# A change to a kernel

A Trainium2 kernel in raw Bass. Each change is traced through the code before it is run; then its result is given, and at the end why.

## The inputs

From the reference program:

~~~python
kernel_name = 'mk_vit_tower_postln_d4_tok_img768_r4_bf567a'
~~~

The reference program's inputs, by name, type and shape:

~~~text
x: float32 [16, 3, 96, 96]
L0_tok_W: float32 [192, 768]
L0_tok_b: float32 [192]
L0_tok_cls_tok: float32 [1, 1, 192]
L0_tok_pos_emb: float32 [1, 37, 192]
L0_attn_W_attn: float32 [192, 576]
L0_attn_b_attn: float32 [576]
L0_attn_W_proj: float32 [192, 192]
L0_attn_b_proj: float32 [192]
L0_ffn_slot_params: float32 [192, 8, 4]
L0_ffn_scale: float32 []
L0_ffn_W_down: float32 [8, 192, 24]
L0_ffn_b_down: float32 [8, 24]
L0_ffn_W_up: float32 [8, 24, 192]
L0_ffn_b_up: float32 [8, 192]
L1_attn_Wq: float32 [192, 192]
L1_attn_bq: float32 [192]
L1_attn_Wk: float32 [192, 192]
L1_attn_bk: float32 [192]
L1_attn_Wv: float32 [192, 192]
L1_attn_bv: float32 [192]
L1_attn_Wp: float32 [192, 192]
L1_attn_bp: float32 [192]
L1_ffn_Wr: float32 [192, 8]
L1_ffn_w1: float32 [8, 192, 768]
L1_ffn_w3: float32 [8, 192, 768]
L1_ffn_w2: float32 [8, 768, 192]
L1_ffn_s1: float32 [192, 768]
L1_ffn_s3: float32 [192, 768]
L1_ffn_s2: float32 [768, 192]
L2_attn_qkv_w: float32 [576, 192]
L2_attn_qkv_b: float32 [576]
L2_attn_out_w: float32 [192, 192]
L2_attn_out_b: float32 [192]
L2_attn_rel_pos_emb: float32 [33, 16]
L2_ffn_Wr: float32 [192, 8]
L2_ffn_br: float32 [8]
L2_ffn_Wgu: float32 [8, 192, 384]
L2_ffn_bgu: float32 [8, 384]
L2_ffn_Wd: float32 [8, 192, 192]
L2_ffn_bd: float32 [8, 192]
L3_attn_w_qkv: float32 [576, 192]
L3_ffn_gate_w: float32 [16, 192]
L3_ffn_w1: float32 [16, 512, 192]
L3_ffn_w2: float32 [16, 192, 512]
L3_ffn_w3: float32 [16, 512, 192]
L3_ffn_sw1: float32 [1024, 192]
L3_ffn_sw2: float32 [192, 1024]
L3_ffn_sw3: float32 [1024, 192]
~~~

## The kernel

This version passes the check below. Parts that the changes do not touch are left out, as marked.

~~~python
from contextlib import ExitStack
import numpy as np
import concourse.bass as bass
from concourse import mybir
F32 = mybir.dt.float32
BF16 = mybir.dt.bfloat16
F16 = mybir.dt.float16
ACT = mybir.ActivationFunctionType
ALU = mybir.AluOpType
AX = mybir.AxisListType
B, T, D, H = 16, 37, 192, 12
HD = D // H
# ... lines 13 to 16 left out
HALF = N // 2
G, GH = 4, 3
GK, GD = GH * T, GH * HD
SECOND = 64
SR = SECOND + T
BANK = 512
SPLIT = 256.0
# ... lines 24 to 33 left out
FFN = {1: (6, 8, 6, 128, 1), 2: (0, 8, 2, 96, 2), 3: (8, 16, 4, 128, 1)}
# ... lines 35 to 44 left out
def attention_names(layer):
    kinds = ("q", "qs", "k", "ks") if layer == 1 else ("q", "k")
    return [f"att{layer}_w{n}" for n in kinds + ("v",)] + [f"att{layer}_{n}" for n in ("bias", "wp", "bv", "bp")]
# ... lines 48 to 59 left out
def patch_embedding(nc, I, h, held, const, raw):
    with ExitStack() as ctx:
# ... lines 62 to 74 left out
        product = sem("tok_product_ready")
        done = sem("tok_done")
        with nc.Block() as block:
# ... lines 78 to 90 left out
            def _(pe):
                for k in range(KC):
                    pe.wait_ge(loaded[k], 32)
                    for j in range(NP):
                        mm = pe.matmul(acc[:, j, 0:D], lhsT=x[:, k, j * PT:(j + 1) * PT], rhs=w[:, k, :],
                                       start=(k == 0), stop=(k == KC - 1))
                        if k == KC - 1:
                            mm.then_inc(product, 1)
# ... lines 99 to 110 left out
            def _(dve):
# ... lines 112 to 114 left out
                for j in range(NP):
                    dve.wait_ge(product, j + 1)
                    dve.tensor_tensor(h[:, j, :], acc[:, j, 0:D], pos[:, :], ALU.add).then_inc(done, 1)
def to_feature_major(nc, src, dst, ident, tag):
    with ExitStack() as ctx:
        sb, ps, sem = alloc(nc, ctx)
        tp = ps(tag + "_tp", [C, 4, BANK])
        ready = sem(tag + "_tp_ready")
        copied = sem(tag + "_tp_copied")
        with nc.Block() as block:
            @block.tensor
            def _(pe):
                for half in range(2):
                    turn_half(pe, src, tp, half, ident, ready)
            @block.scalar
            def _(act):
                for half in range(2):
                    keep_half(act, tp, dst, half, ready, copied)
def turn_half(pe, src, tp, half, ident, ready):
    for c in range(2):
# ... lines 135 to 137 left out
        mm.then_inc(ready, 1)
def keep_half(act, tp, dst, half, ready, copied):
    for c in range(2):
        act.wait_ge(ready, 2 * half + c + 1)
# ... lines 142 to 154 left out
    for half in range(2):
# ... lines 156 to 167 left out
    for half in range(2):
# ... lines 169 to 203 left out
def norm_to_feature_major(nc, h, dst, const, tag, split=None):
    ident = const["ident"]
    with ExitStack() as ctx:
# ... lines 207 to 209 left out
        ready = sem(tag + "_tp_ready")
# ... lines 211 to 220 left out
        with nc.Block() as block:
            @block.tensor
            def _(pe):
                for half in range(2):
                    pe.wait_ge(n.normalised, (half + 1) * (NP // 2))
                    turn_half(pe, h, tp, half, ident, ready)
# ... lines 227 to 237 left out
            def _(act):
                for half in range(2):
# ... lines 240 to 246 left out
                    keep_half(act, tp, dst, half, ready, copied)
# ... lines 248 to 268 left out
def attention(nc, I, layer, h, hT, const, held):
# ... lines 270 to 273 left out
    with ExitStack() as ctx:
        sb, ps, sem = alloc(nc, ctx)
        w = {n: held[f"{p}_w{n}"] for n in kinds + ["v"]}
        wp, bias, bv, bp = (held[f"{p}_{n}"] for n in ("wp", "bias", "bv", "bp"))
# ... lines 278 to 293 left out
        def stage_x(act, j, k):
            for c in range(2):
                act.activation(x_stage[:, k, c, :, :, :],
                               hT[:, c, bass.ds(j * PT, PT)].rearrange("p (b t) -> p b t", b=2)
                               .unsqueeze(2).to_broadcast([C, 2, GH, T]), ACT.Copy).then_inc(x_staged, 1)
        with ExitStack() as pre:
            _, pps, psem = alloc(nc, pre)
            acc = pps(p + "_acc", [128, 8, BANK])
            product = psem(p + "_product_ready")
            taken = psem(p + "_product_taken")
# ... lines 304 to 307 left out
            with nc.Block() as block:
# ... lines 309 to 322 left out
                def _(pe):
# ... lines 324 to 326 left out
                    mm.then_inc(product, 1)
                    for s in range(4):
                        co, half = s // 2, s % 2
                        for m, name in enumerate(kinds):
# ... lines 331 to 333 left out
                            elif n > 8:
                                pe.wait_ge(taken, n - 8)
# ... lines 336 to 339 left out
                            mm.then_inc(product, 1)
                    if rel:
                        pe.wait_ge(taken, 4 * KN)
# ... lines 343 to 351 left out
                def _(act):
                    for j in range(2):
                        stage_x(act, j, j)
                    if not rope:
                        for s in range(4):
                            co, half = s // 2, s % 2
                            for m, name in enumerate(kinds):
                                n = 1 + s * KN + m
                                act.wait_ge(product, n + 1)
                                dst = qT if name == "q" else kT
                                act.activation(dst[:, co, half * HALF:(half + 1) * HALF],
                                               acc[0:C, n % 8, 0:HALF], ACT.Identity,
                                               bias=bias[:, co, m:m + 1]).then_inc(taken, 1)
# ... lines 365 to 373 left out
                def _(dve):
                    dve.wait_ge(product, 1)
                    dve.tensor_tensor(bp[:, :], bp[:, :], acc[0:PT, 0, 0:D], ALU.add).then_inc(bias_taken, 1)
                    if rope:
                        for s in range(4):
                            co, half = s // 2, s % 2
                            for m in range(2):
                                dst = (qT, kT)[m]
                                for t in range(2):
                                    n = 1 + s * KN + 2 * m + t
                                    dve.wait_ge(product, n + 1)
                                    src = acc[0:C, n % 8, 0:HALF].rearrange("p (b t) -> p b t", t=T)
                                    out = (straight, turned)[t][:, m, :].rearrange("p (b t) -> p b t", t=T)
                                    dve.scalar_tensor_tensor(out, src, bias[:, co, 2 * m + t:2 * m + t + 1],
                                                             table[:, t, :].unsqueeze(1).to_broadcast([C, B // 2, T]),
                                                             ALU.add, ALU.mult).then_inc(taken, 1)
                                dve.wait_ge(taken, s * KN + 2 * m + 2)
                                dve.tensor_tensor(dst[:, co, half * HALF:(half + 1) * HALF], straight[:, m, :],
                                                  turned[:, m, :], ALU.add)
        with ExitStack() as main:
# ... lines 394 to 428 left out
            def stage_k(engine, j, k, done):
                for c in range(2):
                    engine.tensor_tensor(k_blocks[:, k, c, :, :, :],
                                         kT[:, c, bass.ds(j * PT, PT)].rearrange("p (b t) -> p b t", b=2)
# ... lines 433 to 435 left out
            with nc.Block() as block:
                @block.sync
                def _(sp):
# ... lines 439 to 441 left out
                    if rel:
                        for i in range(4):
                            sp.wait_ge(grid_stored[i], 32)
                        def rel_pair(i, k, later):
                            if later:
                                sp.wait_ge(scores, 2 * i + k - 1)
                            for img in range(2):
                                src = bass.AP(grid_dram.tensor, (2 * i + k) * (PT * H * SHIFTS) + img * T * H * SHIFTS + T - 1,
# ... lines 450 to 454 left out
                        with sp.Fori(1, NP // 2) as i:
# ... lines 456 to 458 left out
                def _(pool):
                    stage_k(pool, 0, 0, staged)
                    with pool.Fori(1, NP // 2) as i:
# ... lines 462 to 466 left out
                def _(pe):
# ... lines 468 to 478 left out
                    def score(i, k, later):
# ... lines 480 to 483 left out
                        elif k == 0:
# ... lines 485 to 541 left out
                    with pe.Fori(1, NP // 2 - 1) as i:
# ... lines 543 to 545 left out
                def _(act):
                    def stage_q(j, k):
                        act.activation(q_stage[:, k, :, :], qT[:, :, bass.ds(j * PT, PT)], ACT.Copy).then_inc(q_staged, 1)
# ... lines 549 to 551 left out
                    def body(i, later, left):
                        for k in range(2):
                            t = 2 * i + k
                            act.wait_ge(turned_s, t + 1)
                            if later:
                                act.wait_ge(o_ready, t - 1)
                            act.activation(probsT[:, k, :, :].rearrange("p g s -> p (g s)"), t_ps[0:GK, k, 0:G * SR],
                                           ACT.Copy).then_inc(pT_copied, 1)
                            if left or k == 0:
                                exponentials(t + 1, 1 - k)
                            act.wait_ge(o_ready, t + 1)
                            if later:
                                act.wait_ge(y_ready, t - 1)
                            act.activation(oT[:, k, :, :].rearrange("p g s -> p (g s)"), oy_ps[0:GD, k, 0:G * PT],
                                           ACT.Copy).then_inc(o_copied, 1)
                            if left >= 2 + k and (later or k == 1):
                                act.wait_ge(values, t + 2)
                                stage_x(act, t + 3, 1 - k)
                            if left >= 2 + k:
                                act.wait_ge(scores, t + 2)
                                stage_q(t + 3, 1 - k)
# ... lines 573 to 581 left out
                    with act.Fori(1, NP // 2 - 2) as i:
# ... lines 583 to 586 left out
                def _(dve):
# ... lines 588 to 606 left out
                    def add(t, k):
                        dve.wait_ge(y_ready, t + 1)
                        hj = h[:, bass.ds(t, 1), :].rearrange("p a d -> p (a d)")
                        dve.tensor_tensor(hj, hj, y_of(k), ALU.add).then_inc(added, 1)
                    def body(i, later, more):
                        for k in range(2):
                            t = 2 * i + k
                            dve.wait_ge(exped, t + 1)
                            dve.tensor_reduce(total[:, k, :], heads(probs[:, k, :]), AX.X, ALU.add).then_inc(totaled, 1)
                            dve.wait_ge(totaled, t + 1)
                            dve.reciprocal(total[:, k, :], total[:, k, :]).then_inc(inverted, 1)
                            dve.wait_ge(inverted, t + 1)
                            dve.tensor_tensor(heads(probs[:, k, :]), heads(probs[:, k, :]),
                                              total[:, k, :].unsqueeze(2).to_broadcast([SR, H, T]),
                                              ALU.mult).then_inc(weighted, 1)
                            if more or k == 0:
                                shift(t + 1, 1 - k, later or k == 1)
                                if later or k == 1:
                                    value_blocks(t + 1, 1 - k, True)
                            if later or k == 1:
                                add(t - 1, 1 - k)
# ... lines 628 to 632 left out
                    with dve.Fori(1, NP // 2 - 1) as i:
# ... lines 634 to 636 left out
def soft_mixture(nc, h, unit, unitT, const, held):
    ident = const["ident"]
    with ExitStack() as ctx:
        sb, ps, sem = alloc(nc, ctx)
        slots, scale, down, bdown, up, bup, own_expert, own_image, own_image4 = (
            held["sm_" + n] for n in ("slots", "scale", "down", "bdown", "up", "bup", "own_expert", "own_image", "own_image4"))
# ... lines 643 to 684 left out
        with nc.Block() as block:
# ... lines 686 to 691 left out
            def _(pe):
# ... lines 693 to 726 left out
                for q in range(4):
                    for e in range(2):
                        mm = pe.matmul(t_ps[:, q // 2, (q % 2) * D:(q % 2 + 1) * D], lhsT=masked[:, e, q * 128:(q + 1) * 128],
                                       rhs=up[:, e, :], start=(e == 0), stop=(e == 1))
# ... lines 731 to 739 left out
            def _(act):
# ... lines 741 to 751 left out
                for e in range(2):
                    act.wait_ge(hid, e + 1)
                    act.activation(hidden[:, e, :], l_ps[0:C, e, :], ACT.Gelu, bias=bdown[:, e:e + 1]).then_inc(gelued, 1)
# ... lines 755 to 824 left out
def router(nc, layer, hT, comb, comb_dram, const, held):
    shared, E, upe, M, per_body = FFN[layer]
# ... lines 827 to 924 left out
def capacity(nc, comb, comb_dram, rows, held):
    E = FFN[1][1]
    PER = 3 * NP - 1
    with ExitStack() as ctx:
        sb, ps, sem = alloc(nc, ctx)
        before = sb("cap_before", [PT, 2, NP, N], BF16)
# ... lines 931 to 939 left out
        with nc.Block() as block:
            @block.sync
            def _(sp):
                def body(i, again):
                    for k in range(2):
                        if again:
                            sp.wait_ge(loaded[k], 16 * i)
                        src = bass.AP(comb_dram.tensor, (2 * i + k) * N, [[0, 128], [1, N]])
                        sp.dma_start(rows[:, bass.ds(1 + 2 * i + k, 1), :].rearrange("p a n -> p (a n)"),
                                     src).then_inc(loaded[k], 16)
                body(0, False)
                with sp.Fori(1, E // 2) as i:
# ... lines 952 to 957 left out
            def _(dve):
                def mask(e, k):
                    row = rows[:, bass.ds(1 + e, 1), :].rearrange("p a n -> p (a n)")
                    dve.wait_ge(ranked, e + 1)
                    for half in range(2):
                        cols = slice(half * HALF, (half + 1) * HALF)
                        dve.scalar_tensor_tensor(row[:, cols], rank[:, 2 * k + half, 0:HALF], float(CAPACITY),
                                                 row[:, cols], ALU.is_lt, ALU.mult).then_inc(masked, 1)
                def body(i, again):
                    for k in range(2):
                        e = 2 * i + k
                        row = rows[0:PT, bass.ds(1 + e, 1), :].rearrange("p a n -> p (a n)")
                        dve.wait_ge(loaded[k], 16 * i + 16)
                        if again:
                            dve.wait_ge(ranked, e - 1)
                        for j in range(NP):
                            own = comb[:, j, bass.ds(e, 1)]
                            end = (j + 1) * PT
                            dve.tensor_scalar(before[:, k, j, 0:end], row[:, 0:end], own, None, ALU.is_lt).then_inc(compared, 1)
                            if end < N:
                                dve.tensor_scalar(before[:, k, j, end:N], row[:, end:N], own, None, ALU.is_le).then_inc(compared, 1)
                            dve.scalar_tensor_tensor(tied[:, k, j, :], row[:, end - PT:end], own, later[:, :],
                                                     ALU.is_equal, ALU.mult).then_inc(compared, 1)
                        if again or k == 1:
                            mask(2 * i + k - 1, 1 - k)
                body(0, False)
                with dve.Fori(1, E // 2) as i:
# ... lines 985 to 987 left out
            def _(pe):
                pe.wait_ge(ones_ready, 1)
                def body(i, again):
                    for k in range(2):
                        e = 2 * i + k
                        if again:
                            pe.wait_ge(masked, 2 * (e - 1))
                        for half in range(2):
                            for j in range(NP):
                                if half == 0:
                                    pe.wait_ge(compared, PER * e + min(3 * j + 3, PER))
                                pe.matmul(rank[:, 2 * k + half, 0:HALF], lhsT=ones[:, :],
                                          rhs=before[:, k, j, half * HALF:(half + 1) * HALF],
                                          start=(j == 0), stop=False, skip_group_check=True)
                            for q in range(NP // 2):
                                mm = pe.matmul(rank[:, 2 * k + half, q * PT:(q + 1) * PT], lhsT=ones[:, :],
                                               rhs=tied[:, k, half * (NP // 2) + q, :],
                                               start=False, stop=True, skip_group_check=True)
                        mm.then_inc(ranked, 1)
                body(0, False)
                with pe.Fori(1, E // 2) as i:
                    body(i, True)
def experts(nc, I, layer, h, split, weights_dram, const, rows=None):
    shared, E, upe, M, per_body = FFN[layer]
    p = f"ffn{layer}"
    ring = upe * per_body
    units = shared + E * upe
    bodies = units // ring
    plain = shared // upe
    S = 2 * ring
    rest = D - 128
    WG, WR, WD = 0, 2 * M, 4 * M
    WEND = WD + D
    ALPHA, LIMIT = 1.702, 7.0
    GU = SPLIT * SPLIT
    clamped = layer == 2
    lag = 3
    ident = const["ident"]
    with ExitStack() as ctx:
        sb, ps, sem = alloc(nc, ctx)
        w = sb(p + "_w", [128, ring, WEND])
        w_high = sb(p + "_w_high", [128, ring, WEND], F16)
        w_low = sb(p + "_w_low", [128, ring, WEND], F16)
        given = rows is not None
        if not given:
            rows = sb(p + "_rows", [128, plain + E, N])
        silu = sb(p + "_silu", [M, 2, HALF])
        up = sb(p + "_up", [M, 2, HALF])
        inner = sb(p + "_inner", [M, 4, HALF])
        high = sb(p + "_inner_high", [M, 4, HALF], F16)
        low = sb(p + "_inner_low", [M, 4, HALF], F16)
        yT = sb(p + "_yT", [C, 2, N])
        gu_ps = ps(p + "_gu_ps", [128, 4, BANK])
        y_ps = ps(p + "_y_ps", [128, 4, BANK])
        loaded = [sem(f"{p}_unit_loaded{k}") for k in range(ring)]
        rows_loaded = sem(p + "_rows_loaded")
        rows_set = sem(p + "_rows_set")
        w_high_ready = sem(p + "_w_high_ready")
        w_low_ready = sem(p + "_w_low_ready")
        gu = sem(p + "_gate_up_ready")
        taken = sem(p + "_gate_up_taken")
        silued = sem(p + "_silu_ready")
        product = sem(p + "_product_ready")
        ready = sem(p + "_inner_ready")
        high_ready = sem(p + "_inner_high_ready")
        low_ready = sem(p + "_inner_low_ready")
        downed = sem(p + "_down_done")
        kept = sem(p + "_yT_kept")
        turned = sem(p + "_y_ready")
        added = sem(p + "_added")
        if clamped:
            gate = sb(p + "_gate", [M, 2, HALF])
            ubias = sb(p + "_ubias", [M, E * upe, 2])
            dbias = sb(p + "_dbias", [E, D])
            combT = sb(p + "_combT", [E, N])
            small = sem(p + "_small_loaded")
            first_rows_loaded = sem(p + "_first_rows_loaded")
            scaled = sem(p + "_biases_scaled")
            gated = sem(p + "_gate_clamped")
            upped = sem(p + "_up_clamped")
        with nc.Block() as block:
            @block.sync
            def _(sp):
                def load(i, k):
                    sp.dma_start(w[:, k, :], I[p + "_w"][bass.ds(i * ring + k, 1), :, :].rearrange("a p m -> p (a m)")
                                 ).then_inc(loaded[k], 16)
                load(0, 0)
                load(0, 1)
                if clamped:
                    sp.dma_start(ubias[:, :, :], I[p + "_ubias"]).then_inc(small, 16)
                    sp.dma_start(dbias[:, :], I[p + "_dbias"]).then_inc(small, 16)
                    sp.dma_start(combT[:, :], weights_dram).then_inc(small, 16)
                    sp.dma_start(rows[:, 0:per_body, :].rearrange("p e n -> p (e n)"),
                                 bass.AP(weights_dram.tensor, 0, [[0, 128], [1, per_body * N]])).then_inc(first_rows_loaded, 16)
                for k in range(2, ring):
                    load(0, k)
                if clamped:
                    sp.dma_start(rows[:, per_body:, :].rearrange("p e n -> p (e n)"),
                                 bass.AP(weights_dram.tensor, per_body * N, [[0, 128], [1, (E - per_body) * N]])
                                 ).then_inc(rows_loaded, 16)
                elif not given:
                    sp.dma_start(rows[:, plain:, :].rearrange("p e n -> p (e n)"),
                                 bass.AP(weights_dram.tensor, 0, [[0, 128], [1, E * N]])).then_inc(rows_loaded, 16)
                with sp.Fori(1, bodies) as i:
                    for k in range(ring):
                        sp.wait_ge(w_low_ready, (i - 1) * ring + k + 1)
                        load(i, k)
            @block.gpsimd
            def _(pool):
                if plain and not given:
                    pool.memset(rows[:, 0:plain, :], 1.0).then_inc(rows_set, 1)
                if clamped:
# ... lines 1100 to 1112 stand in the diff
                    k, half = n // 2, n % 2
                    cols = slice(half * HALF, (half + 1) * HALF)
                    for m in range(2):
                        out = gu_ps[0:M, 2 * half + m, 0:HALF]
                        first, second = slice(WG + m * M, WG + (m + 1) * M), slice(WR + m * M, WR + (m + 1) * M)
                        pe.matmul(out, lhsT=w_high[:, k, first], rhs=split[0][:, cols], start=True, stop=False)
                        pe.matmul(out, lhsT=w_high[:, k, first], rhs=split[2][:, cols], start=False, stop=False)
                        pe.matmul(out, lhsT=w_low[:, k, first], rhs=split[0][:, cols], start=False, stop=False)
                        pe.matmul(out, lhsT=w_high[:, k, second], rhs=split[1][:, cols], start=False, stop=False)
                        mm = pe.matmul(out, lhsT=w_low[0:rest, k, second], rhs=split[1][0:rest, cols], start=False, stop=True)
                    mm.then_inc(gu, 1)
                def down(i, n, start=False, stop=False):
                    k, half = n // 2, n % 2
                    pe.wait_ge(low_ready, i * S + n + 1)
                    for c in range(2):
                        out = y_ps[0:C, 2 * half + c, 0:HALF]
                        cols = slice(WD + c * C, WD + (c + 1) * C)
                        pe.matmul(out, lhsT=w_high[0:M, k, cols], rhs=high[:, n % 4, :], start=start, stop=False, skip_group_check=True)
                        pe.matmul(out, lhsT=w_high[0:M, k, cols], rhs=low[:, n % 4, :], start=False, stop=False, skip_group_check=True)
                        mm = pe.matmul(out, lhsT=w_low[0:M, k, cols], rhs=high[:, n % 4, :], start=False, stop=stop, skip_group_check=True)
                    mm.then_inc(downed, 1)
                def body(i, again):
                    for n in range(S):
                        if n % 2 == 0:
                            pe.wait_ge(w_low_ready, i * ring + n // 2 + 1)
                        if again or n >= 2:
                            pe.wait_ge(taken, i * S + n - 1)
                        gate_up(i, n)
                        if n >= lag:
                            down(i, n - lag, start=not again and not clamped and n < lag + 2)
                        elif again:
                            down(i - 1, S + n - lag)
                if clamped:
                    pe.wait_ge(scaled, 2)
                    for half in range(2):
                        for c in range(2):
                            pe.matmul(y_ps[0:C, 2 * half + c, 0:HALF], lhsT=dbias[:, c * C:(c + 1) * C],
                                      rhs=combT[:, half * HALF:(half + 1) * HALF], start=True, stop=False,
                                      skip_group_check=True)
                body(0, False)
                with pe.Fori(1, bodies) as i:
                    body(i, True)
                for n in range(S - lag, S):
                    down(bodies - 1, n, stop=n >= S - 2)
                for j in range(NP):
                    if j % 4 == 0:
                        pe.wait_ge(kept, 2 * (j // 4) + 2)
                    for c in range(2):
                        mm = pe.transpose(gu_ps[0:PT, j // 2, (j % 2) * D + c * C:(j % 2) * D + (c + 1) * C],
                                          yT[:, c, j * PT:(j + 1) * PT], ident[0:C, 0:C])
                    mm.then_inc(turned, 1)
            @block.scalar
            def _(act):
                def split_unit(i, k, again):
                    act.wait_ge(loaded[k], 16 * i + 16)
                    if again:
                        act.wait_ge(downed, (i - 1) * S + 2 * k + 2)
                    act.activation(w_high[:, k, :], w[:, k, :], ACT.Copy, scale=SPLIT).then_inc(w_high_ready, 1)
                def keep_high(i, n, again):
                    act.wait_ge(ready, i * S + n + 1)
                    if again or n >= 4:
                        act.wait_ge(downed, i * S + n - 3)
                    act.activation(high[:, n % 4, :], inner[:, n % 4, :], ACT.Copy).then_inc(high_ready, 1)
                def body(i, again, more):
                    for n in range(S):
# ... lines 1178 to 1185 stand in the diff
                                           scale=1.0 / GU).then_inc(silued, 1)
                        if n:
                            keep_high(i, n - 1, again)
                        elif again:
                            keep_high(i - 1, S - 1, True)
                        if half == 0:
                            if k + 2 < ring:
                                split_unit(i, k + 2, again)
                            elif more:
                                split_unit(i + 1, k + 2 - ring, True)
                for k in range(2):
                    split_unit(0, k, False)
                body(0, False, True)
                with act.Fori(1, bodies - 1) as i:
                    body(i, True, True)
                body(bodies - 1, True, False)
                keep_high(bodies - 1, S - 1, True)
                act.wait_ge(downed, bodies * S)
                for half in range(2):
                    for c in range(2):
                        act.activation(yT[:, c, half * HALF:(half + 1) * HALF], y_ps[0:C, 2 * half + c, 0:HALF],
                                       ACT.Copy, scale=1.0 / SPLIT).then_inc(kept, 1)
            @block.vector
            def _(dve):
                def split_unit(i, k, again):
                    dve.wait_ge(w_high_ready, i * ring + k + 1)
                    dve.scalar_tensor_tensor(w_low[:, k, :], w[:, k, :], SPLIT, w_high[:, k, :],
                                             ALU.mult, ALU.subtract).then_inc(w_low_ready, 1)
                def take(i, n, again):
                    k, half = n // 2, n % 2
                    s = i * S + n
                    u = bass.ds(i * ring + k, 1)
# ... lines 1218 to 1228 stand in the diff
                        s = i * S + n
                        cols = slice(half * HALF, (half + 1) * HALF)
                        if clamped:
                            if n + 1 < S:
# ... lines 1233 to 1244 stand in the diff
                            dve.wait_ge(silued, s + 1)
                            dve.scalar_tensor_tensor(up[:, half, :], gu_ps[0:M, 2 * half + 1, 0:HALF], 1.0 / GU, silu[:, half, :],
                                                     ALU.mult, ALU.mult).then_inc(taken, 1)
                            dve.wait_ge(taken, s + 1)
# ... lines 1249 to 1255 stand in the diff
                            elif more:
                                split_unit(i + 1, k + 2 - ring, True)
                for k in range(2):
                    split_unit(0, k, False)
                if plain and not given:
                    dve.wait_ge(rows_set, 1)
                if clamped:
                    dve.wait_ge(scaled, 2)
                if clamped:
                    take(0, 0, False)
                    dve.wait_ge(first_rows_loaded, 16)
                body(0, False, True)
                if not given:
                    dve.wait_ge(rows_loaded, 16)
                with dve.Fori(1, bodies - 1) as i:
                    body(i, True, True)
                body(bodies - 1, True, False)
                for q in range(NP // 2):
                    dve.wait_ge(turned, 2 * q + 2)
                    dve.tensor_tensor(h[:, 2 * q:2 * q + 2, :], h[:, 2 * q:2 * q + 2, :],
                                      gu_ps[0:PT, q, 0:2 * D].rearrange("p (a d) -> p a d", a=2), ALU.add).then_inc(added, 1)
def ternary_attention(nc, h, hT, const, held):
    identb = const["identb"]
    with ExitStack() as ctx:
        sb, ps, sem = alloc(nc, ctx)
        W3 = 3 * D
        qT = sb("ta_qT", [C, 2, N], BF16)
        kT = sb("ta_kT", [C, 2, N], BF16)
        tern = sb("ta_tern", [PT, NP, W3], BF16)
        means = sb("ta_means", [128, 3])
        limit = sb("ta_limit", [128, 1])
        out_scale = sb("ta_out_scale", [128, 1])
        ones = const["ones"]
        with ExitStack() as pre:
            psb, pps, psem = alloc(nc, pre)
            w = held["ta_w"]
            wt = psb("ta_wt", [C, 2, W3])
            below = psb("ta_w_below", [C, 2, W3])
            wsum = psb("ta_wsum", [C, 1])
            ws = psb("ta_ws", [128, 1])
            wlim = psb("ta_wlim", [128, 2])
            qkv = psb("ta_qkv", [PT, NP, W3])
            lower = psb("ta_lower", [PT, NP, D], BF16)
            norm1 = psb("ta_norm1", [PT, NP, 3 * H])
            sums = psb("ta_sums", [PT, NP, 3])
            lims = psb("ta_lims", [128, 2, 3])
            acc = pps("ta_acc", [128, 4, BANK])
            stat = pps("ta_stat", [128, BANK])
            trans = pps("ta_trans", [128, 2, 2 * BANK], BF16)
            step = psem("ta_weight_step")
            wsummed = psem("ta_weight_sum_ready")
            projected = psem("ta_projected")
            copied = psem("ta_projection_copied")
            normed = psem("ta_norm_step")
            summed = psem("ta_sums_ready")
            mstep = psem("ta_mean_step")
            tready = psem("ta_ternary_ready")
            turned = psem("ta_transposed")
            tcopied = psem("ta_transposed_copied")
            with nc.Block() as block:
                @block.tensor
                def _(pe):
                    pe.wait_ge(step, 1)
                    pe.matmul(stat[:, 0:1], lhsT=ones[0:C, :], rhs=wsum[:, :], start=True, stop=True).then_inc(wsummed, 1)
                    pe.wait_ge(step, 5)
                    for j in range(NP):
                        if j >= 2:
                            pe.wait_ge(copied, 2 * (j - 1))
                        for part in range(2):
                            for c in range(2):
                                mm = pe.matmul(acc[0:PT, 2 * (j % 2) + part, 0:W3 // 2], lhsT=hT[:, c, j * PT:(j + 1) * PT],
                                               rhs=wt[:, c, part * (W3 // 2):(part + 1) * (W3 // 2)],
                                               start=(c == 0), stop=(c == 1))
                            mm.then_inc(projected, 1)
                    pe.wait_ge(summed, NP)
                    pe.matmul(stat[:, 0:3 * NP], lhsT=ones[0:PT, :], rhs=sums[:, :, :].rearrange("p j a -> p (j a)"),
                              start=True, stop=True).then_inc(wsummed, 1)
                    for a in range(2):
                        pe.wait_ge(tready, a + 1)
                        for c in range(2):
# ... lines 1336 to 1398 left out
        with ExitStack() as main:
# ... lines 1400 to 1422 left out
            with nc.Block() as block:
                @block.gpsimd
                def _(pool):
                    def body(i, later):
                        for k in range(2):
                            j = 2 * i + k
                            if later:
                                pool.wait_ge(scores, j - 1)
                            pool.tensor_copy(q_stage[:, k, :, :], qT[:, :, bass.ds(j * PT, PT)]).then_inc(staged, 1)
                            for c in range(2):
                                pool.tensor_tensor(k_blocks[:, k, c, :, :, :],
                                                   kT[:, c, bass.ds(j * PT, PT)].rearrange("p (b t) -> p b t", b=2)
                                                   .unsqueeze(2).to_broadcast([C, 2, HC, T]),
                                                   const["own_head"][:, :].unsqueeze(1).unsqueeze(3)
                                                   .to_broadcast([C, 2, HC, T]), ALU.mult).then_inc(staged, 1)
                    body(0, False)
                    with pool.Fori(1, NP // 2) as i:
                        body(i, True)
                @block.tensor
                def _(pe):
                    pe.wait_ge(cleared, 1)
                    def body(i, later):
                        for k in range(2):
                            j = 2 * i + k
                            pe.wait_ge(staged, 3 * j + 3)
                            if later:
                                pe.wait_ge(dotted, j - 1)
                            for c in range(2):
                                for img in range(2):
                                    mm = pe.matmul(s_ps[img * SECOND:img * SECOND + T, k, c * HC * T:(c + 1) * HC * T],
                                                   lhsT=q_stage[:, k, c, img * T:(img + 1) * T],
                                                   rhs=k_blocks[:, k, c, img, :, :].rearrange("p a t -> p (a t)"),
                                                   start=True, stop=True)
                            mm.then_inc(scores, 1)
                    body(0, False)
                    with pe.Fori(1, NP // 2) as i:
# ... lines 1459 to 1462 left out
                def _(dve):
                    dve.memset(s_ps[:, :, :], 0.0).then_inc(cleared, 1)
                    def body(i):
                        for k in range(2):
                            j = 2 * i + k
                            dve.wait_ge(scores, j + 1)
                            dve.tensor_reduce(dsum[:, bass.ds(j, 1)], s_ps[0:SR, k, 0:H * T], AX.X, ALU.add,
                                              apply_absolute_value=True)
                            dve.tensor_copy(dots[:, bass.ds(j, 1), :].rearrange("p a n -> p (a n)"),
                                            s_ps[0:SR, k, 0:H * T]).then_inc(dotted, 1)
                    with dve.Fori(0, NP // 2) as i:
# ... lines 1474 to 1504 left out
            with nc.Block() as block:
                @block.tensor
                def _(pe):
                    def value(i, k, later):
# ... lines 1509 to 1511 left out
                        for img in range(2):
                            mm = pe.matmul(v_ps[0:GK, k, img * D:(img + 1) * D], lhsT=const["copy_keys"][:, img, :],
                                           rhs=tern[:, bass.ds(j, 1), 2 * D:3 * D].rearrange("p a d -> p (a d)"),
                                           start=True, stop=True)
                        mm.then_inc(values, 1)
                    def body(i, later, more):
                        for k in range(2):
                            t = 2 * i + k
                            pe.wait_ge(rounded, t + 1)
                            if later:
                                pe.wait_ge(pT_copied, t - 1)
                            for g in range(G):
                                mm = pe.transpose(t_ps[0:GK, k, g * 128:g * 128 + SR],
                                                  probs[:, k, g * GK:(g + 1) * GK], identb[0:SR, 0:SR])
                            mm.then_inc(turned_s, 1)
                            if more:
                                value(i + 1, k, True)
                            pe.wait_ge(pT_copied, t + 1)
                            pe.wait_ge(v_ready, t + 1)
                            if later:
                                pe.wait_ge(added, t - 1)
                            for img in range(2):
                                for g in range(G):
                                    mm = pe.matmul(oy_ps[0:GD, k, g * PT + img * T:g * PT + (img + 1) * T],
                                                   lhsT=v_blocks[:, k, img, g * GD:(g + 1) * GD],
                                                   rhs=probsT[:, k, g, img * SECOND:img * SECOND + T],
                                                   start=True, stop=True)
                            mm.then_inc(o_ready, 1)
                            pe.wait_ge(o_copied, t + 1)
                            for g in range(G):
                                mm = pe.matmul(y_of(k), lhsT=oT[:, k, g, :], rhs=const["place"][:, g, :],
                                               start=(g == 0), stop=(g == G - 1))
                            mm.then_inc(y_ready, 1)
# ... lines 1545 to 1547 left out
                    with pe.Fori(1, NP // 2 - 1) as i:
# ... lines 1549 to 1551 left out
                def _(act):
                    def body(i, later):
                        for k in range(2):
                            t = 2 * i + k
                            act.wait_ge(turned_s, t + 1)
                            if later:
                                act.wait_ge(o_ready, t - 1)
                            act.activation(probsT[:, k, :, :],
                                           t_ps[0:GK, k, 0:G * 128].rearrange("p (g s) -> p g s", g=G)[:, :, 0:SR],
                                           ACT.Copy).then_inc(pT_copied, 1)
                            act.wait_ge(o_ready, t + 1)
                            if later:
                                act.wait_ge(y_ready, t - 1)
                            act.activation(oT[:, k, :, :].rearrange("p g s -> p (g s)"), oy_ps[0:GD, k, 0:G * PT],
                                           ACT.Copy).then_inc(o_copied, 1)
                    body(0, False)
                    with act.Fori(1, NP // 2) as i:
                        body(i, True)
                @block.vector
                def _(dve):
                    def round_scores(n, k, later):
                        dn = dots[:, bass.ds(n, 1), :].rearrange("p a n -> p (a n)")
# ... lines 1574 to 1589 left out
                    def add(t, k):
                        dve.wait_ge(y_ready, t + 1)
                        hj = h[:, bass.ds(t, 1), :].rearrange("p a d -> p (a d)")
                        dve.scalar_tensor_tensor(hj, y_of(k), out_scale[0:PT, 0:1], hj,
                                                 ALU.mult, ALU.add).then_inc(added, 1)
                    def body(i, later, more):
                        for k in range(2):
                            t = 2 * i + k
                            if more or k == 0:
                                round_scores(t + 1, 1 - k, later or k == 1)
                                value_blocks(t + 1, 1 - k, later or k == 1)
                            if later or k == 1:
                                add(t - 1, 1 - k)
# ... lines 1603 to 1605 left out
                    with dve.Fori(1, NP // 2 - 1) as i:
# ... lines 1607 to 1618 left out
                 "half": sb("half", [C, 2, SP]), "own_head": sb("own_head", [C, HC]),
# ... lines 1620 to 1669 left out
def shape_constants():
# ... lines 1671 to 1676 left out
    row, col = np.arange(GK)[:, None] // T, (np.arange(D)[None, :] // HD) % GH
    k["own_key"] = (row == col).astype(np.float32)
# ... lines 1679 to 1713 left out
def layouts(x):
# ... lines 1715 to 1752 left out
    def units(gate, up, down, M):
        e, inner = gate.shape[0], gate.shape[2]
        n = inner // M
        gu = np.stack([gate.reshape(e, D, n, M), up.reshape(e, D, n, M)], 3).transpose(0, 2, 1, 3, 4).reshape(e * n, D, 2 * M)
        dn = np.zeros((e * n, 128, D), np.float32)
        dn[:, :M] = down.reshape(e * n, M, D)
# ... lines 1759 to 1775 left out
def kernel(**inputs):
# ... lines 1777 to 1783 left out
    for layer in (1, 2, 3):
        I[f"comb_scratch{layer}"] = nc.dram_tensor(f"comb_scratch{layer}", (FFN[layer][1], N), F32, kind="Internal").ap()
# ... lines 1786 to 1789 left out
~~~

## The check

Each version is built for the chip and then run in the instruction-level simulator with its race detector on. The run must end, and the outputs must be finite and agree with the reference within bounds. A version can fail by a data race, a semaphore race, a deadlock, NaN or inf, wrong values, a read of memory that it has not written, or a refusal by the build. The simulator fills memory that was never written with NaN and refuses most reads of bytes that still belong to an earlier tile.

## Change 1, to the kernel above

~~~diff
--- before.py
+++ after.py
@@ -1100,13 +1100,30 @@
                     pool.wait_ge(small, 48)
                     pool.tensor_scalar(ubias[:, :, :], ubias[:, :, :], GU, None, ALU.mult).then_inc(scaled, 1)
                     pool.tensor_scalar(dbias[:, :], dbias[:, :], SPLIT, None, ALU.mult).then_inc(scaled, 1)
+                def clamp_up(i, n):
+                    half = n % 2
+                    pool.tensor_scalar(up[:, half, :], up[:, half, :], LIMIT * GU, -LIMIT * GU, ALU.min, ALU.max).then_inc(upped, 1)
                 def keep_low(i, n):
                     pool.wait_ge(high_ready, i * S + n + 1)
                     pool.tensor_tensor(low[:, n % 4, :], inner[:, n % 4, :], high[:, n % 4, :],
                                        ALU.subtract).then_inc(low_ready, 1)
-                with pool.Fori(0, bodies) as i:
-                    for n in range(S):
-                        keep_low(i, n)
+                if clamped:
+                    def body(i, again):
+                        for n in range(S):
+                            pool.wait_ge(taken, i * S + n + 1)
+                            if n:
+                                keep_low(i, n - 1)
+                            elif again:
+                                keep_low(i - 1, S - 1)
+                            clamp_up(i, n)
+                    body(0, False)
+                    with pool.Fori(1, bodies) as i:
+                        body(i, True)
+                    keep_low(bodies - 1, S - 1)
+                else:
+                    with pool.Fori(0, bodies) as i:
+                        for n in range(S):
+                            keep_low(i, n)
             @block.tensor
             def _(pe):
                 def gate_up(i, n):
@@ -1178,8 +1195,12 @@
                         k, half = n // 2, n % 2
                         s = i * S + n
                         if clamped:
+                            if again or n >= 2:
+                                act.wait_ge(ready, s - 1)
                             act.wait_ge(gated, s + 1)
                             act.activation(silu[:, half, :], gate[:, half, :], ACT.Silu, scale=ALPHA / GU).then_inc(silued, 1)
+                            act.activation(up[:, half, :], gu_ps[0:M, 2 * half + 1, 0:HALF], ACT.Identity,
+                                           bias=ubias[:, bass.ds(i * ring + k, 1), 1]).then_inc(taken, 1)
                         else:
                             act.wait_ge(gu, s + 1)
                             act.activation(silu[:, half, :], gu_ps[0:M, 2 * half, 0:HALF], ACT.Silu,
@@ -1218,11 +1239,8 @@
                     dve.wait_ge(gu, s + 1)
                     if again or n >= 2:
                         dve.wait_ge(silued, s - 1)
-                        dve.wait_ge(ready, s - 1)
                     dve.tensor_scalar(gate[:, half, :], gu_ps[0:M, 2 * half, 0:HALF], ubias[:, u, 0], LIMIT * GU,
                                       ALU.add, ALU.min).then_inc(gated, 1)
-                    dve.tensor_scalar(up[:, half, :], gu_ps[0:M, 2 * half + 1, 0:HALF], ubias[:, u, 1], LIMIT * GU,
-                                      ALU.add, ALU.min).then_inc(taken, 1)
                 def body(i, again, more):
                     for n in range(S):
                         k, half = n // 2, n % 2
@@ -1233,12 +1251,10 @@
                                 take(i, n + 1, again)
                             elif more:
                                 take(i + 1, 0, True)
-                            dve.wait_ge(taken, s + 1)
-                            dve.tensor_scalar(up[:, half, :], up[:, half, :], -LIMIT * GU, GU, ALU.max, ALU.add).then_inc(upped, 1)
                             dve.wait_ge(silued, s + 1)
                             dve.wait_ge(upped, s + 1)
-                            dve.scalar_tensor_tensor(up[:, half, :], silu[:, half, :], 1.0 / (ALPHA * GU), up[:, half, :],
-                                                     ALU.mult, ALU.mult).then_inc(product, 1)
+                            dve.scalar_tensor_tensor(up[:, half, :], up[:, half, :], GU, silu[:, half, :],
+                                                     ALU.add, ALU.mult).then_inc(product, 1)
                             dve.wait_ge(product, s + 1)
                         else:
                             dve.wait_ge(gu, s + 1)
@@ -1249,7 +1265,11 @@
                         row = rows[0:M, bass.ds(i * per_body + k // upe, 1), cols].rearrange("p a n -> p (a n)")
                         if again or n >= 4:
                             dve.wait_ge(low_ready, s - 3)
-                        dve.tensor_tensor(inner[:, n % 4, :], up[:, half, :], row, ALU.mult).then_inc(ready, 1)
+                        if clamped:
+                            dve.scalar_tensor_tensor(inner[:, n % 4, :], up[:, half, :], 1.0 / (ALPHA * GU), row,
+                                                     ALU.mult, ALU.mult).then_inc(ready, 1)
+                        else:
+                            dve.tensor_tensor(inner[:, n % 4, :], up[:, half, :], row, ALU.mult).then_inc(ready, 1)
                         if half == 0:
                             if k + 2 < ring:
                                 split_unit(i, k + 2, again)
~~~

### Trace

1. The diff, hunk by hunk.
   - Pool: adds `clamp_up` (in place on `up[:, half, :]`, increments `upped`). For `clamped`, the `keep_low` loop becomes a loop with lag one and a tail call.
   - ACT: adds a wait on `ready` at `s - 1`, and an Identity activation from PSUM bank `2 * half + 1` into `up`, with bias `ubias[..., 1]`, incrementing `taken`.
   - DVE `take`: drops the `ready` wait and the `up` operation that incremented `taken`.
   - DVE body: drops the wait on `taken` and the max/add operation. The product becomes `(up + GU) * silu`.
   - DVE `inner`: becomes `up * 1/(ALPHA*GU) * row` when clamped.

2. Constants. `clamped` is layer 2, `FFN[2] = (0, 8, 2, 96, 2)`. So ring = 4, units = 16, bodies = 4, S = 8 and M = 96, giving global steps s = 0..31. The other layers take the `else` branches, which keep the old instructions.

3. Do the values agree? Before, min to 7·GU, max to -7·GU, add GU, then times silu/(ALPHA·GU), then times row. Now ACT forms gu + bias, Pool clamps both ways, DVE adds GU and multiplies by silu, and the last operation applies 1/(ALPHA·GU) and row. The product is the same and only fp32 rounding moves. With GU = 65536, up + GU is at most 524288, far from overflow.

4. Is the bias ready and legal? `ubias` is [96, 16, 2], and Pool scales all of it under `scaled`. ACT has no wait on `scaled`, but it waits `gated >= s + 1`. DVE issues the first `take` after `dve.wait_ge(scaled, 2)`, so `gated` carries that order. The slice at `bass.ds(i * ring + k, 1), 1` is [96, 1], the form the passing DVE operand had. The Trainium skill's ScalarE page takes a per-partition pointer bias. Indices run 0..15, in bounds.

5. Other operands. ACT reads PSUM fp32 and writes SBUF fp32. Pool touches only `up` in SBUF. The DVE operations have `up`, `silu` and `row` all starting at partition 0. All are legal, and no buffer grows.

6. Can ACT read bank `2 * half + 1` too early or be overwritten? `gated >= s + 1` follows DVE's wait on `gu >= s + 1`, so PE has finished both groups of that half. PE rewrites at step s after `taken >= s - 1`, which is ACT's read of step s-2. The gate bank of step s-2 was read by DVE before `gated` reached s-1, which ACT awaited before that `taken`. Both banks are covered. While ACT reads bank 1 or 3, DVE reads bank 0 or 2, and PE works on the other half's banks.

7. `up[:, half, :]` has four accesses per step: ACT write, Pool clamp, DVE product, DVE inner.
   - s = 0: ACT sets `taken` 1, Pool waits for 1 and sets `upped` 1, DVE waits `upped` 1, sets `product` 1, waits for it, then reads for `inner` and sets `ready` 1.
   - s = 2: ACT waits `ready >= 1`, which is the inner of step 0, the last reader of half 0.
   - s = 9: it waits 8, inner of step 7, same half.
   - s = 31: it waits 30, inner of step 29.
   The chain closes on each reuse.

8. `silu` and `gate` reuse. ACT overwrites `silu[half]` after the same `ready` wait, so after the product of step s-2. DVE writes `gate` at step s after `silued >= s - 1`, the ACT read of step s-2. Removing `ready` from `take` loses nothing, since `take` no longer writes `up`.

9. Does the split of `taken` disturb counts? In the clamped case ACT adds exactly one per step, in order, and DVE adds none. Its waiters are PE (`s - 1`) and Pool (`s + 1`). Each semaphore (`upped` Pool, `taken` ACT, `gated` DVE) has a single incrementing engine in the loop, so no mixed increments meet a wait.

10. Does Pool's lag deadlock? Pool at step s waits `taken s+1`, then `keep_low(s-1)` waits `high_ready s`, then it clamps s. `keep_high(s-1)` on ACT stands after its Identity at step s and needs `ready s`, from DVE step s-1. That needed `upped s`, Pool's clamp of step s-1, already done. `keep_high(s-1)` also needs `downed >= s - 4`, down(s-5), which PE issues in its step s-2 needing `low_ready s-4`. No loop arises.

11. DVE step s before its inner: `take(s+1)` needs `gu s+2`. PE step s+1 needs `taken s`, ACT's step s-1, and before that down(s-3) needing `low_ready s-2`. Pool gives that at its step s-2 from `high_ready s-2`, which needs `ready s-2`. All lie in the past. DVE's own `low_ready >= s - 3` comes from Pool step s-3.

12. ACT `split_unit` at even s waits `downed >= s - 2` (s = 8: for k = 2, (1-1)*8+4+2 = 6). That is down(s-3) = down(5), in PE step 8 after gate_up(8). It needs `taken 7` and `low_ready 6`, the latter from Pool step 6. At s = 8 ACT has already issued its Identity, so PE is free. The weights for gate_up(8) were split by DVE at step 4, so they do not depend on this split.

13. Edges. Pool s = 0 has no `keep_low`. At s = 8, `keep_low(0, 7)` waits `high_ready` 8. The tail `keep_low(3, 7)` waits 32, given by ACT's tail `keep_high(bodies - 1, S - 1)`, which needs `ready` 32. PE's tail downs 29..31 need `low_ready` 30..32. ACT then waits `downed` 32. The count of `keep_low` calls is 7 + 24 + 1 = 32.

14. `inner`, `high` and `low` slots n % 4. DVE overwrites `inner` after `low_ready s-3`, so after Pool's read of s-4, which followed ACT's `high_ready`. Pool overwrites `low` of step s after `high_ready s+1`, and ACT waited `downed s-3` first, so PE has read slot s-4. Moving `keep_low` later only delays it.

15. The final transposes into `gu_ps` wait `kept`, incremented by ACT after all its PSUM reads and, through `gated`, after DVE's gate reads. The dropped DVE wait on `taken` is therefore not needed there.

16. Weighing. No fault was found. The riskiest new access is ACT's write of `up[:, half, :]` over a buffer that Pool and DVE also use, closed by `act.wait_ge(ready, s - 1)`. Next is Pool's added dependence on ACT before the clamp, which steps 10 to 13 show to be acyclic. The forecast is a pass.

Verdict before the run: it passes the check (chance of passing: 92 in 100).

### Result

The version passed the check.

## Why change 1 passed

A near version produced NaN or inf:

~~~text
NonfiniteError: ffn2_inner_high has 9 nonfinite elements, 0.0316722972972973%
~~~

From that version to this one:

~~~diff
--- before.py
+++ after.py
@@ -1266,5 +1266,9 @@
                         if again or n >= 4:
                             dve.wait_ge(low_ready, s - 3)
-                        dve.tensor_tensor(inner[:, n % 4, :], up[:, half, :], row, ALU.mult).then_inc(ready, 1)
+                        if clamped:
+                            dve.scalar_tensor_tensor(inner[:, n % 4, :], up[:, half, :], 1.0 / (ALPHA * GU), row,
+                                                     ALU.mult, ALU.mult).then_inc(ready, 1)
+                        else:
+                            dve.tensor_tensor(inner[:, n % 4, :], up[:, half, :], row, ALU.mult).then_inc(ready, 1)
                         if half == 0:
                             if k + 2 < ring:
~~~

The easiest place to break was the scale. The changed product is `up[:, half, :], GU, silu[:, half, :]` with `ALU.add, ALU.mult`. It no longer carries the factor `1.0 / (ALPHA * GU)` that stood beside `silu` in the removed lines. With GU = 65536 and ALPHA = 1.702, the intermediate is about 111,542 times the intended value. That is harmless in `up`, an fp32 tile.

The factor must return before `keep_high` copies `inner` into `high`, which is declared `F16` and holds finite values only up to 65504. The line that keeps this right is `dve.scalar_tensor_tensor(inner[:, n % 4, :], up[:, half, :], 1.0 / (ALPHA * GU), row, ...)`.

The near version used the plain `tensor_tensor` multiply by `row` there. Any correctly scaled element above about 0.587 in magnitude then exceeds the fp16 range. The message names `ffn2_inner_high`. Its 0.0316722972972973% is 9 of 28416, which fits one 96 by 296 slot. So few overflowed likely because most products with the router weights are small.

The deciding rule is the range of fp16 applied to the tile's declared dtype; it comes from the code, and the message confirms the tile. The moved operations stay ordered: `dve.wait_ge(upped, s + 1)` precedes the product and `dve.wait_ge(product, s + 1)` precedes `inner`.

The trace in hindsight. The forecast was right. Step 3 decided the values: it followed the factor to the last operation, the line whose absence broke the near version. It tested range only for fp32 in `up` and never named the `F16` tile `high`, where a missing factor overflows, so that risk was closed by algebra alone. Steps 6 to 15 closed the ordering and deadlock risks, and their counts hold on recounting: 7 + 24 + 1 = 32 calls of `keep_low`. Step 15 is worded too widely: `kept` reaches 2, the first value PE waits for, while ACT still has two reads of `y_ps` to make. All its reads of `gu_ps` are done by then, so the conclusion of the step stands. The result settles, for the simulator, the doubts about bias readiness, reuse of `up` and the lagged Pool loop. A chip run was not run.

To carry over. When a scale factor is moved from one operation to a later one in an fp32 chain, check that it is applied before the first narrow copy, here the fp16 `high`, and compare the unscaled magnitude with that dtype's range.
